# Reordering of the first FFN tile across all engines (second norm/quantise, last context add, maxima transpose), with the low-part subtraction split in the last tile

A Trainium2 kernel in raw Bass, reviewed for correctness before it was run.

## The reference

~~~python
import numpy as np
import jax
import jax.numpy as jnp
def _softmax(x, axis=-1):
    return jax.nn.softmax(x, axis=axis)
def _gelu(x):
    return jax.nn.gelu(x, approximate=True)
def _silu(x):
    return jax.nn.silu(x)
def _sigmoid(x):
    return jax.nn.sigmoid(x)
def _layernorm(x, axis=-1, eps=1e-05):
    m = jnp.mean(x, axis=axis, keepdims=True)
    v = jnp.var(x, axis=axis, keepdims=True)
    return (x - m) / jnp.sqrt(v + eps)
def _scatter_add(tgt, idx, src, axis=0):
    return tgt.at[idx].add(src)
def _segment_sum(src, seg, n):
    return jax.ops.segment_sum(src, seg, n)
kernel_name = 'mk_seq_postln_d1_jaxref_r2_4bfdb3'
def setup_inputs(seed: int=0):
    np.random.seed(seed)
    _w = jnp.asarray
    def _L0_attn_setup():
        import jax, jax.numpy as jnp
        import numpy as np
        NUM_HEADS = 16
        HIDDEN = 512
        HEAD = HIDDEN // NUM_HEADS
        key = jax.random.key(seed)
        k1, k2 = jax.random.split(key)
        embeddings = jax.random.normal(k1, (4, 1024, HIDDEN), dtype=jnp.float32)
        w_qkv = jax.random.normal(k2, (HIDDEN, 3 * HIDDEN), dtype=jnp.float32) * (1.0 / np.sqrt(HIDDEN))
        return {'embeddings': embeddings, 'w_qkv': w_qkv}
    _L0_attn_in = _L0_attn_setup()
    def _L0_ffn_setup():
        import jax, jax.numpy as jnp
        import numpy as np
        BLOCK = 16
        _GRID = jnp.array([0.0, 0.5, 1.0, 1.5, 2.0, 3.0, 4.0, 6.0], dtype=jnp.float32)
        _MID = jnp.array([0.25, 0.75, 1.25, 1.75, 2.5, 3.5, 5.0], dtype=jnp.float32)
        def fp4_quant_dequant(x):
            shape = x.shape
            xb = x.reshape(shape[:-1] + (shape[-1] // BLOCK, BLOCK))
            scale = jnp.max(jnp.abs(xb), axis=-1, keepdims=True) / 6.0
            scale = jnp.maximum(scale, jnp.float32(1e-12))
            xn = xb / scale
            idx = jnp.searchsorted(_MID, jnp.abs(xn))
            q = _GRID[idx] * jnp.sign(xn) * scale
            return q.reshape(shape)
        def fp4_linear(x, w):
            xq = fp4_quant_dequant(x)
            wq = fp4_quant_dequant(w)
            return jnp.einsum('bsk,nk->bsn', xq, wq)
        key = jax.random.key(seed)
        k1, k2, k3, k4 = jax.random.split(key, 4)
        H, I = (512, 1408)
        x = jax.random.normal(k1, (4, 2048, H), dtype=jnp.float32)
        w_gate = jax.random.normal(k2, (I, H), dtype=jnp.float32) * 0.02
        w_up = jax.random.normal(k3, (I, H), dtype=jnp.float32) * 0.02
        w_down = jax.random.normal(k4, (H, I), dtype=jnp.float32) * 0.02
        return {'x': x, 'w_gate': w_gate, 'w_up': w_up, 'w_down': w_down}
    _L0_ffn_in = _L0_ffn_setup()
    _d = {'L0_attn_embeddings': _L0_attn_in['embeddings'], 'L0_attn_w_qkv': _L0_attn_in['w_qkv'], 'L0_ffn_w_gate': _L0_ffn_in['w_gate'], 'L0_ffn_w_up': _L0_ffn_in['w_up'], 'L0_ffn_w_down': _L0_ffn_in['w_down']}
    _x0 = _d['L0_attn_embeddings']
    _d['L0_attn_embeddings'] = jax.random.normal(jax.random.fold_in(jax.random.key(seed), 1), (8, 1024, 512), dtype=_x0.dtype)
    del _x0
    return _d
def reference(L0_attn_embeddings, L0_attn_w_qkv, L0_ffn_w_gate, L0_ffn_w_up, L0_ffn_w_down):
    def _L0_attn_ref(embeddings, w_qkv):
        import jax, jax.numpy as jnp
        import numpy as np
        NUM_HEADS = 16
        HIDDEN = 512
        HEAD = HIDDEN // NUM_HEADS
        b, s, h = embeddings.shape
        result = embeddings @ w_qkv
        result = result.reshape(b, s, 3, NUM_HEADS, HEAD)
        q = jnp.transpose(result[:, :, 0], (0, 2, 1, 3))
        k = jnp.transpose(result[:, :, 1], (0, 2, 1, 3))
        v = jnp.transpose(result[:, :, 2], (0, 2, 1, 3))
        scores = jnp.einsum('bnqd,bnkd->bnqk', q, k) / jnp.sqrt(jnp.float32(h))
        probs = jax.nn.softmax(scores, axis=-1)
        ctx = jnp.einsum('bnqk,bnkd->bnqd', probs, v)
        out = jnp.transpose(ctx, (0, 2, 1, 3)).reshape(b, s, h)
        return out
    def _L0_ffn_ref(x, w_gate, w_up, w_down):
        import jax, jax.numpy as jnp
        import numpy as np
        BLOCK = 16
        _GRID = jnp.array([0.0, 0.5, 1.0, 1.5, 2.0, 3.0, 4.0, 6.0], dtype=jnp.float32)
        _MID = jnp.array([0.25, 0.75, 1.25, 1.75, 2.5, 3.5, 5.0], dtype=jnp.float32)
        def fp4_quant_dequant(x):
            shape = x.shape
            xb = x.reshape(shape[:-1] + (shape[-1] // BLOCK, BLOCK))
            scale = jnp.max(jnp.abs(xb), axis=-1, keepdims=True) / 6.0
            scale = jnp.maximum(scale, jnp.float32(1e-12))
            xn = xb / scale
            idx = jnp.searchsorted(_MID, jnp.abs(xn))
            q = _GRID[idx] * jnp.sign(xn) * scale
            return q.reshape(shape)
        def fp4_linear(x, w):
            xq = fp4_quant_dequant(x)
            wq = fp4_quant_dequant(w)
            return jnp.einsum('bsk,nk->bsn', xq, wq)
        gate = fp4_linear(x, w_gate)
        y = fp4_linear(x, w_up)
        h = jax.nn.silu(gate) * y
        return fp4_linear(h, w_down)
    x = L0_attn_embeddings
    x = _layernorm(x + _L0_attn_ref(x, L0_attn_w_qkv), axis=-1)
    x = _layernorm(x + _L0_ffn_ref(x, L0_ffn_w_gate, L0_ffn_w_up, L0_ffn_w_down), axis=-1)
    return x
_drawn_inputs = setup_inputs
def setup_inputs(seed=0):
    import zlib
    import numpy as np
    out = dict(_drawn_inputs(seed))
    spreads = {}
    factors = {}
    for name, (base, spread) in spreads.items():
        noise = np.random.default_rng([zlib.crc32(name.encode()), seed]).standard_normal(out[name].shape)
        drawn = base * np.exp(spread * noise) if base else spread * noise
        out[name] = jnp.asarray(drawn.astype(out[name].dtype))
    for name, factor in factors.items():
        out[name] = (out[name] * factor).astype(out[name].dtype)
    return out
~~~

## The kernel before

This version passed the check below.

Parts that the change does not touch are left out, as marked.

~~~python
import concourse.bass as bass
from concourse import mybir
from contextlib import ExitStack
F32 = mybir.dt.float32
BF16 = mybir.dt.bfloat16
F16 = mybir.dt.float16
U16 = mybir.dt.uint16
U32 = mybir.dt.uint32
ALU = mybir.AluOpType
ACT = mybir.ActivationFunctionType
AX_X = mybir.AxisListType.X
B, S, H, I = 8, 1024, 512, 1408
HEADS, HD = 16, 32
P = 128
TILES = S // P
KH, KI = H // P, I // P
GROUP = P // HD
GROUPS = HEADS // GROUP
PAIRS = HEADS // 2
BANK = 512
HALVES = S // BANK
SCALE = 1.0 / float(H) ** 0.5
EPS = 1e-5
BLK = 16
HI, LO = 0, 1
PRODUCTS = ((HI, HI), (HI, LO), (LO, HI))
Q_STACK, K_STACK = (HI, HI, LO), (HI, LO, HI)
STACK = len(Q_STACK) * HD
STACK_M = STACK + 2
PAIR_ROWS = 2 * HD + HD + 1
STACK_DMAS = len(Q_STACK) * GROUP
MAX_JOBS = 2 * TILES * HALVES
TILE_K = BANK // P
PROJ_JOBS = 6
CHUNKS = ((0, 512), (512, 512), (1024, I - 1024))
H_PIECES = (slice(0, I // 2), slice(I // 2, I))
ROUND = 1.5 * 2.0 ** 22
GAIN_X = 256.0
GAIN_W = 2.0 ** 13
BELOW = 1.0 - 2.0 ** -23
def projection(g):
    return [("proj", g, j) for j in range(PROJ_JOBS)]
def maxima_of(p):
    return [("max", p, n) for n in range(MAX_JOBS)] + [("neg", p, 0)]
PROJ_QUARTERS = {"proj": (0, 4), "proj_a": (0, 1), "proj_b": (1, 3), "proj_c": (3, 4)}
MAX_STEPS = (3, 5, 5, 5, 5, 5, 4, 0)
MAX_STEPS_LAST = (4, 5, 5, 5, 6, 3, 2, 0)
BEFORE_FFN = sum(MAX_STEPS_LAST) - 2
LAST_CTX = 5
def pair_jobs(p, t):
    ends = p == PAIRS - 1
    counts = MAX_STEPS_LAST if ends else MAX_STEPS
    m = [("max", p + 1, n) for n in range(sum(counts[:t]), sum(counts[:t + 1]))]
    if p % 2 == 0 and t < (PROJ_JOBS if p // 2 + 1 < GROUPS else PROJ_JOBS - 1):
        proj = [(kind, p // 2 + 1, t) for kind in ("proj_a", "proj_b", "proj_c")]
        return m[0:1], proj[0:1] + m[1:2] + proj[1:2] + m[2:3] + proj[2:3], m[3:4], m[4:]
    other = []
    if p > 0 and t == (2 if ends else TILES - 2):
        other += [("ctx", p - 1, 0)]
    if p > 0 and t == (3 if ends else TILES - 1):
        other += [("ctx", p - 1, 1)]
    if ends and t == LAST_CTX:
        other += [("ctx", p, 0)]
    if p == PAIRS - 3:
        other += [("xT", t, 0)]
    if t == TILES - 1 and not ends:
        other += [("neg", p + 1, 0)]
    if other:
        return m[0:1], m[1:2] + other, m[2:3], m[3:]
    return m[0:1], m[1:2], m[2:4], m[4:]
def first_jobs():
    proj = [(kind, GROUPS, PROJ_JOBS - 1) for kind in ("proj_a", "proj_b", "proj_c")]
    return proj[0:2] + [("xhT", 0, 0)] + proj[2:3]
def tile_jobs(i):
    if i == 0:
        m = [("max", PAIRS, n) for n in range(sum(MAX_STEPS_LAST), MAX_JOBS)]
        return m, [("ctx", PAIRS - 1, 1), ("neg", PAIRS, 0)], [], [("xhT", 1, 0)]
    parts = [("hT", i - 1, n) for n in range(len(CHUNKS))]
    return [], parts[0:1], parts[1:], [("xhT", i + 1, 0)] if i + 1 < TILES else [("hT", i, 0)]
def ffn_jobs():
    jobs = first_jobs()
    for i in range(TILES):
        for part in tile_jobs(i):
            jobs += part
    return jobs + [("hT", TILES - 1, 1), ("hT", TILES - 1, 2)]
class Ring:
    def __init__(self, jobs, first_group, first_pair):
        ended = [(kind.replace("proj_c", "proj"), a, j) for kind, a, j in jobs if kind not in ("proj_a", "proj_b")]
        self.number = {job: n for n, job in enumerate(ended)}
        self.slot, self.before = {}, {}
        self.first_group, self.first_pair = first_group, first_pair
        last_in, turn, held = [None, None], 0, None
        for kind, a, j in jobs:
            if kind == "proj_b":
                continue
            if kind == "proj_c":
                turn, held = 1 - held, None
                continue
            slot = turn if held is None else 1 - held
            job = ("proj" if kind == "proj_a" else kind, a, j)
            self.slot[self.number[job]], self.before[job] = slot, last_in[slot]
            last_in[slot] = job
            if kind == "proj_a":
                held = slot
# ... lines 105 to 111 left out
def post_ln_block(nc, x_in, w_qkv, w_gate, w_up, w_down, out):
    ctx = ExitStack()
    with ctx:
        def sb(name, shape, dt):
            return ctx.enter_context(nc.sbuf_tensor(name, shape, dt))
        def pb(name, shape, dt):
            return ctx.enter_context(nc.psum_tensor(name, shape, dt))
        sems = []
        def sem(name):
            s = ctx.enter_context(nc.semaphore(name))
# ... lines 122 to 132 left out
        xT = sb("xT", [P, 2, KH, S], BF16)
        x1 = sb("x1", [P, 4, H], F32)
        ident = sb("ident", [P, P], BF16)
        identf = sb("identf", [P, P], F32)
# ... lines 137 to 139 left out
        mx = sb("mx", [P, MAX_JOBS], F32)
        neg = sb("neg", [P, 2 * TILES], F32)
        neg2 = sb("neg2", [P, 2, 2 * TILES], BF16)
        negT = sb("negT", [2 * 2 * TILES, P], BF16)
# ... lines 144 to 154 left out
        WORDS = 10400
        arena = sb("arena", [P, WORDS], F32)
        def carve(at, n, dt):
            words = n if dt == F32 else n // 2
            ap = arena[:, at:at + words]
            return (ap if dt == F32 else ap.bitcast(dt)), at + words
        at = 0
        qs_odd, at = carve(at, GROUP * S, BF16)
# ... lines 163 to 187 left out
        hT = hT_f.rearrange("p (i n) -> p i n", n=P)
        xhT = xhT_f.rearrange("p (i n) -> p i n", n=P)
        sg = sg_f.rearrange("p (b n) -> p b n", b=2)
        x1_f = x1[:, :, :].rearrange("p b n -> p (b n)")
        raw = [x1_f[:, 0:2 * H], x1_f[:, 2 * H:4 * H], spare[:, 0:2 * H], spare[:, 2 * H:4 * H]]
        x_f = x[:, :, :].rearrange("p t n -> p (t n)")
# ... lines 194 to 198 left out
        SC = [pb(f"SC{h_}", [P, S], F32) for h_ in range(2)]
        CT = pb("CT", [P, S], F32)
        R = [pb(f"R{i}", [P, BANK], F32) for i in range(2)]
        GU = [(SC[i][:, 0:BANK], SC[i][:, BANK:S]) for i in range(2)]
        Y = [CT[:, 0:BANK], CT[:, BANK:S]]
        def kept(t):
            return x[:, t, :]
        def staged(t):
            return x1[:, t % 2, :]
        def pieces(i):
            cols = H_PIECES if i < TILES - 1 else [chunk_cols(c) for c in range(len(CHUNKS))]
            return [(len(H_PIECES) * i + n, c) for n, c in enumerate(cols)]
        def pieces_before(i, col):
            return len(H_PIECES) * i + sum(c.start < col for _, c in pieces(i))
        def chunk_cols(c):
            return slice(CHUNKS[c][0], CHUNKS[c][0] + CHUNKS[c][1])
# ... lines 215 to 245 left out
        rstd_done = sem("rstd_done")
        x1_done = sem("x1_done")
        rx_done = sem("rx_done")
        qx_done = sem("qx_done")
# ... lines 250 to 263 left out
        o_done = sem("o_done")
        stored = [sem("stored0"), sem("stored1")]
        qkv_loaded = [sem("qkv_loaded0"), sem("qkv_loaded1")]
        wqkv_hi = sem("wqkv_hi")
# ... lines 268 to 284 left out
        def quantise(link, src, z, width, gain_, scale, rounded, done, scale_free, known=None,
# ... lines 286 to 288 left out
            if known is None:
                link(nc.vector.tensor_reduce(am, blocks_of(src), AX_X, ALU.max, apply_absolute_value=True))
            else:
                am = known
            scale_free()
# ... lines 294 to 301 left out
            link(nc.vector.tensor_scalar(pp, pp, 1.0, ROUND, ALU.max, ALU.mult))
            link(nc.vector.tensor_tensor(z, z, pp, ALU.add))
            rounded_free()
            nc.vector.tensor_tensor(rounded, z, pp, ALU.subtract).then_inc(done, 1)
# ... lines 306 to 322 left out
        def scalar_ring(act, ring, x_of):
# ... lines 324 to 333 left out
            def projected(g, j):
                n, gi = ring.number[("proj", g, j)], ring.group(g)
                act.wait_ge(ring_full, n + 1)
                if j < 4:
# ... lines 338 to 340 left out
                    nc.scalar.activation(split[:, which, HI, half * BANK:(half + 1) * BANK], ring_of(ring, n)[:, :],
                                         ACT.Copy).then_inc(qk_hi, 1)
                else:
                    if gi >= 1:
                        act.wait_ge(pv_done, 2 * TILES * (g - 1))
# ... lines 346 to 350 left out
        def vector_ring(dve, link, ring, x_of):
# ... lines 352 to 362 left out
            def maximum(p, j):
# ... lines 364 to 366 left out
                if j == MAX_JOBS - 1:
                    dve.wait_ge(max_done, MAX_JOBS * (pi + 1))
                    link(nc.vector.tensor_reduce(neg[:, :], mx[:, :].rearrange("p (m k) -> p m k", k=HALVES),
                                                 AX_X, ALU.max, negate=True))
                    link(nc.vector.tensor_copy(neg2[:, HI, :], neg[:, :]))
                    nc.vector.tensor_tensor(neg2[:, LO, :], neg[:, :], neg2[:, HI, :],
                                            ALU.subtract).then_inc(neg_done, 1)
            def maxima_transposed(p):
                n, pi = ring.number[("neg", p, 0)], ring.pair(p)
                dve.wait_ge(ring_full, n + 1)
                if pi >= 1:
                    dve.wait_ge(m_loaded, 32 * pi)
                nc.vector.tensor_copy(negT[:, :], ring_of(ring, n)[0:4 * TILES, :].bitcast(BF16)[:, 0:P]).then_inc(negT_done, 1)
            return x_low, projected_low, maximum, maxima_transposed
        def tensor_ring(pe, ring):
            def take(job):
# ... lines 383 to 391 left out
                elif kind == "max":
                    pe.wait_ge(max_done, MAX_JOBS * ring.pair(a) + j + 1)
                elif kind == "neg":
                    pe.wait_ge(negT_done, ring.pair(a) + 1)
                elif kind == "ctx":
                    pe.wait_ge(ctx_done, 2 * a + j + 1)
                elif kind == "xhT":
# ... lines 399 to 403 left out
            def do(job):
# ... lines 405 to 444 left out
                elif kind == "neg":
                    pe.wait_ge(neg_done, ring.pair(a) + 1)
                    last = nc.tensor.transpose(ring_of(ring, n)[0:4 * TILES, :].bitcast(BF16)[:, 0:P],
                                               neg2[:, :, :].rearrange("p a m -> p (a m)"), ident[:, :])
                elif kind == "ctx":
                    pe.wait_ge(ctxT_done, a + 1 + (a == PAIRS - 1 and j == 1))
                    for i in range(TILES // 2):
# ... lines 452 to 458 left out
        DOWN_PARTS = (KI // 2 + 1, KI // 2)
        DOWN_ROUNDS = KH * len(DOWN_PARTS)
        ROUNDS = DOWN_ROUNDS + KI
        GU_BLOCKS = 2 * H // BLK
# ... lines 463 to 467 left out
        def round_width(r):
            return down_part(r)[2] * P if is_down(r) else 2 * H
        def parts_of(r):
            return w_hp[r % 2].bitcast(BF16 if is_down(r) else F16).rearrange("p (a n) -> p a n", a=2)
        def gate_up_tile(m):
            return (w_gate, w_up)[m // KI][m % KI * P:(m % KI + 1) * P, :]
        loads = []
        for n in range(KI):
            loads += [("round", n)] if n < DOWN_ROUNDS else []
            loads += [("max", n)]
        loads += [("round", r) for r in range(DOWN_ROUNDS, ROUNDS)]
# ... lines 479 to 485 left out
        with nc.Block() as block:
            @block.sync
            def _(sp):
# ... lines 489 to 493 left out
                def load_weights(n):
                    if n >= len(raw):
                        kind, r = loads[n - len(raw)]
                        sp.wait_ge(*((w_amax, r + 1) if kind == "max" else (rh_done, r + 1)))
                    kind, r = loads[n]
                    b = n % len(raw)
                    if kind == "round" and is_down(r):
                        m, first, tiles = down_part(r)
                        w = tiles * P // 2
                        for k in range(2):
                            c = first * P + k * w
                            sp.dma_start(raw[b][:, k * w:(k + 1) * w],
                                         w_down[m * P:(m + 1) * P, c:c + w]).then_inc(w_loaded[b], 16)
                    else:
                        n = r if kind == "max" else r - DOWN_ROUNDS
                        for k in range(2):
                            sp.dma_start(raw[b][:, k * H:(k + 1) * H], gate_up_tile(2 * n + k)).then_inc(w_loaded[b], 16)
# ... lines 511 to 565 left out
            def _(act):
# ... lines 567 to 573 left out
                def turned(r):
                    for n in range(2):
                        j = w_ring.number[("wT", r, n)]
                        act.wait_ge(ring_full, j + 1)
                        if is_down(r):
                            m, first, tiles = down_part(r)
                            nc.scalar.activation(wd[:, n * KI + first:n * KI + first + tiles, m * P:(m + 1) * P],
                                                 ring_16(w_ring, j, tiles), ACT.Copy).then_inc(wT_done, 1)
                        else:
                            c = (2 * (r - DOWN_ROUNDS) + n) * P
                            nc.scalar.activation(wgu[:, :, c:c + P], ring_16(w_ring, j, 2 * KH, F16),
# ... lines 585 to 604 left out
            def _(dve):
                link = linker(dve, chain)
                x_low, projected_low, maximum, maxima_transposed = vector_ring(dve, link, w_ring, kept)
                nc.vector.memset(ks_even[STACK:STACK_M, :, :], 1.0).then_inc(const_done, 1)
                nc.vector.memset(v_even[:, :, :, HD:HD + 1], 1.0).then_inc(const_done, 1)
                nc.vector.memset(CT[:, :], 0.0).then_inc(const_done, 1)
                def quantise_round(r):
# ... lines 612 to 621 left out
                    first = (r - DOWN_ROUNDS) * GU_BLOCKS
                    quantise(link, src[:, 0:w], src[:, 0:w], w, None if is_down(r) else w_gain,
                             w_sc[r % 2][:, 0:w // BLK], r_h[:, 0:w], rh_done, scale_free,
                             None if is_down(r) else amax_gu[:, first:first + GU_BLOCKS], rounded_free)
                for kind, r in loads[:load_number[("round", DOWN_ROUNDS)]]:
                    if kind == "round":
# ... lines 628 to 650 left out
                for j in range(MAX_JOBS):
                    maximum(PAIRS, j)
                maxima_transposed(PAIRS)
            @block.tensor
            def _(pe):
                take, do = tensor_ring(pe, w_ring)
                pe.wait_ge(const_done, 7)
                for r in range(ROUNDS):
# ... lines 659 to 664 left out
                    for n in range(2):
# ... lines 666 to 668 left out
                        if is_down(r):
                            tiles = down_part(r)[2]
                            for k in range(tiles):
                                last = nc.tensor.transpose(ring_16(w_ring, j, tiles)[:, k, :],
                                                           parts_of(r)[:, n, k * P:(k + 1) * P], ident[:, :])
                        else:
                            for i in range(2 * KH):
                                part, k = divmod(i, KH)
# ... lines 677 to 690 left out
        with nc.Fori(0, B) as b:
            x_next = x_in[(b + 1) % B, :, :].rearrange("(p t) n -> p t n", t=TILES)
            out_b = out[b, :, :].rearrange("(p t) n -> p t n", t=TILES)
            with nc.Block() as block:
                @block.sync
                def _(sp):
# ... lines 697 to 708 left out
                    def keep_x(i):
                        sp.wait_ge(x1_done, i + 1)
                        sp.dma_start(x[:, i, :], x_next[:, i, :]).then_inc(x_kept, 16)
                    def store(i):
                        sp.wait_ge(o_done, i + 1)
                        sp.dma_start(out_b[:, i, :], x1[:, i % 4, :]).then_inc(stored[i % 2], 16)
                    keep_x(0)
                    for i in range(TILES):
# ... lines 717 to 724 left out
                    for par in range(2):
                        sp.wait_ge(stored[par], 16 * TILES // 2)
                @block.gpsimd
                def _(pool):
# ... lines 729 to 731 left out
                    nc.gpsimd.memset(v[1][:, :, :, HD:HD + 1], 1.0).then_inc(ones_done, 1)
                    def add(p, n):
                        pool.wait_ge(ctx_done, 2 * p + n + 1)
                        rows = slice(n * TILES // 2, (n + 1) * TILES // 2)
                        xa = x[:, rows, p * 2 * HD:(p + 1) * 2 * HD]
                        nc.gpsimd.tensor_tensor(xa, xa, ctx_new[:, n, :, :], ALU.add).then_inc(added, 1)
                    for p in range(PAIRS):
                        add(p, 0)
                        if p + 1 < PAIRS:
                            add(p, 1)
                    norms = [0]
                    def inverse_deviation():
                        k = norms[0]
                        norms[0] += 1
                        pool.wait_ge(var_done, k + 1)
                        link(nc.gpsimd.tensor_scalar(var_eps[:, k % 2:k % 2 + 1], mv[:, k % 2, 1:2], EPS, None, ALU.add))
                        nc.gpsimd.tensor_tensor(rstd[:, k % 2:k % 2 + 1], var_eps[:, k % 2:k % 2 + 1],
                                                minus_half[:, :], ALU.pow).then_inc(rstd_done, 1)
                    def scale_x(i):
                        pool.wait_ge(rx_done, i + 1)
                        if i >= 1:
                            pool.wait_ge(xq_lo, i)
                        nc.gpsimd.tensor_tensor(blocks_of(q_x), blocks_of(r_x), spread(sc_x[:, :], H // BLK),
                                                ALU.mult).then_inc(qx_done, 1)
                    def scale_h(i, n):
                        k, cols = pieces(i)[n]
                        pool.wait_ge(rh_done, i + 1 + (n if i == TILES - 1 else 0))
                        if i >= 1:
                            pool.wait_ge(hq_lo, pieces_before(i - 1, cols.stop))
                        c = slice(cols.start // BLK, cols.stop // BLK)
                        nc.gpsimd.tensor_tensor(blocks_of(q_h[:, cols]), blocks_of(r_h[:, cols]),
                                                spread(sc_h[:, c], c.stop - c.start), ALU.mult).then_inc(qh_done, 1)
                    inverse_deviation()
                    scale_x(0)
                    inverse_deviation()
                    for i in range(TILES - 1):
                        scale_x(i + 1)
                        if i == 0:
                            add(PAIRS - 1, 1)
                        if i >= 2:
                            inverse_deviation()
                        if i + 2 < TILES:
                            inverse_deviation()
                        for n in range(len(H_PIECES)):
                            scale_h(i, n)
                    i = TILES - 1
                    for n, (k, cols) in enumerate(pieces(i)):
                        scale_h(i, n)
                        if n < 2:
                            pool.wait_ge(hq_hi, k + 1)
                            nc.gpsimd.tensor_tensor(hp[:, LO, cols], q_h[:, cols], hp[:, HI, cols],
                                                    ALU.subtract).then_inc(hq_lo_last, 1)
                    for _ in range(3):
                        inverse_deviation()
                @block.scalar
                def _(act):
                    x_high, x_transposed, projected = scalar_ring(act, ring, staged)
                    def context(p, cols, steps_done):
                        act.wait_ge(pv_done, steps_done)
                        if p >= 1:
                            act.wait_ge(ring_full, ring.full(("ctx", p - 1, 1)))
                        nc.scalar.activation(ctxT[0:PAIR_ROWS, cols], CT[0:PAIR_ROWS, cols], ACT.Copy).then_inc(ctxT_done, 1)
                    for s, (p, t) in enumerate(steps):
                        for hd in range(2):
                            act.wait_ge(scores_done, 2 * s + hd + 1)
                            if s >= 2:
                                act.wait_ge(pv_done, s - 1)
                            nc.scalar.activation(probs[:, s % 2, hd, :], SC[hd][:, :], ACT.Exp,
                                                 scale=SCALE).then_inc(exp_done, 1)
                        for place in pair_jobs(p, t):
                            for kind, g, j in place:
                                if kind == "proj_c":
                                    projected(g, j)
# ... lines 805 to 815 left out
                    def x_parts(i):
                        act.wait_ge(qx_done, i + 1)
                        if i >= 1:
                            act.wait_ge(ring_full, ring.full(("xhT", i - 1, 0)))
                        nc.scalar.activation(xp[:, HI, :], q_x, ACT.Copy).then_inc(xq_hi, 1)
                    def h_parts(i, n):
# ... lines 822 to 827 left out
                    def x_out(i):
                        n = ring.number[("xhT", i, 0)]
                        act.wait_ge(ring_full, n + 1)
                        if i >= 1:
                            act.wait_ge(gu_done, len(CHUNKS) * i)
                        nc.scalar.activation(xhT, ring_16(ring, n, 2 * KH, F16), ACT.Copy).then_inc(xhT_done, 1)
                    def h_out(i, c):
                        n = ring.number[("hT", i, c)]
                        act.wait_ge(ring_full, n + 1)
                        if i >= 1 and c == 0:
                            act.wait_ge(y_done, i)
                        nc.scalar.activation(hT[:, 2 * TILE_K * c:2 * TILE_K * c + 2 * chunk_tiles(c), :],
                                             ring_16(ring, n, 2 * chunk_tiles(c)), ACT.Copy).then_inc(hT_done, 1)
                    def silu(i, c):
                        k = len(CHUNKS) * i + c
                        act.wait_ge(gu_done, k + 1)
                        if k >= 2:
                            act.wait_ge(h_done, k - 1)
                        nc.scalar.activation(sg[:, k % 2, 0:CHUNKS[c][1]], GU[k % 2][0][:, 0:CHUNKS[c][1]],
                                             ACT.Silu, scale=un_gain).then_inc(silu_done, 1)
                    x_parts(0)
                    context(PAIRS - 1, slice(BANK, S), TILES * PAIRS)
                    x_out(0)
                    projected(GROUPS, PROJ_JOBS - 1)
                    for i in range(TILES):
                        silu(i, 0)
                        if i >= 1:
                            for n in range(len(H_PIECES)):
                                h_parts(i - 1, n)
                        silu(i, 1)
                        if i == 0:
                            x_parts(i + 1)
                        if i >= 1:
                            h_out(i - 1, 0)
                        silu(i, 2)
                        if i >= 1:
                            h_out(i - 1, 1)
                            h_out(i - 1, 2)
                        if 1 <= i < TILES - 1:
                            x_parts(i + 1)
                        if i < TILES - 1:
                            x_out(i + 1)
                    i = TILES - 1
                    h_parts(i, 0)
                    h_parts(i, 1)
                    h_out(i, 0)
                    h_parts(i, 2)
                    h_out(i, 1)
                    h_out(i, 2)
                @block.vector
                def _(dve):
                    link = linker(dve, chain)
                    x_low, projected_low, maximum, maxima_transposed = vector_ring(dve, link, ring, staged)
                    def context_out(p, n_):
                        n, k = ring.number[("ctx", p, n_)], 2 * p + n_
                        dve.wait_ge(ring_full, n + 1)
                        cols = ring_of(ring, n)[:, :].rearrange("p (t c) -> p t c", c=P)
                        link(nc.vector.reciprocal(rec[:, n_, :, :], cols[:, :, HD:PAIR_ROWS:2 * HD]))
                        if k >= 2:
                            dve.wait_ge(added, k - 1)
# ... lines 888 to 892 left out
                    for p, t in steps:
# ... lines 894 to 896 left out
                        for place in pair_jobs(p, t):
                            for kind, a, j in place:
                                if kind == "proj_c" and j < 4:
                                    projected_low(a, j)
                                elif kind == "max" and (p + 1 < PAIRS or j < BEFORE_FFN):
                                    maximum(a, j)
                                elif kind == "neg":
                                    maxima_transposed(a)
                                elif kind == "ctx":
                                    context_out(a, j)
                                elif kind == "xT" and 1 <= t < TILES - 1:
                                    x_low(t + 1)
                    norms = [0]
                    def moments(src):
# ... lines 911 to 914 left out
                        return k
                    def normalise(dst, src, k, done):
                        dve.wait_ge(rstd_done, k + 1)
                        dve.wait_ge(var_done, k + 1)
                        nc.vector.tensor_scalar(dst, src, mv[:, k % 2, 0:1], rstd[:, k % 2:k % 2 + 1],
                                                ALU.subtract, ALU.mult).then_inc(done, 1)
                    def quantise_x(i):
                        dve.wait_ge(x1_done, i + 1)
                        quantise(link, x1[:, i % 4, :], xn, H, GAIN_X, sc_x[:, :], r_x, rx_done,
                                 lambda: dve.wait_ge(qx_done, i) if i >= 1 else None)
                    def low_x(i):
                        dve.wait_ge(xq_hi, i + 1)
                        nc.vector.tensor_tensor(xp[:, LO, :], q_x, xp[:, HI, :], ALU.subtract).then_inc(xq_lo, 1)
                    def low_h(i, n):
                        k, cols = pieces(i)[n]
                        dve.wait_ge(hq_hi, k + 1)
# ... lines 931 to 942 left out
                        dve.wait_ge(silu_done, k + 1)
                        if i >= 1 and c == 0:
                            dve.wait_ge(rh_done, i)
                        nc.vector.scalar_tensor_tensor(h[:, first:first + w], GU[k % 2][1][:, 0:w], un_gain,
                                                       sg[:, k % 2, 0:w], ALU.mult, ALU.mult).then_inc(h_done, 1)
                    def add_ffn(i):
                        dve.wait_ge(y_done, i + 1)
                        nc.vector.tensor_tensor(x1[:, i % 4, :], Y[i % 2], x1[:, i % 4, :], ALU.add).then_inc(y_added, 1)
                    def second_moments(i):
                        dve.wait_ge(y_added, i + 1)
                        return moments(x1[:, i % 4, :])
                    def residual(i):
                        add_ffn(i)
                        return second_moments(i)
                    def second_norm(i, k):
                        normalise(x1[:, i % 4, :], x1[:, i % 4, :], k, o_done)
                    dve.wait_ge(added, 2 * PAIRS - 1)
                    k = moments(x[:, 0, :])
                    maximum(PAIRS, BEFORE_FFN)
                    normalise(x1[:, 0, :], x[:, 0, :], k, x1_done)
                    dve.wait_ge(stack_loaded, 32 * STACK_DMAS * GROUPS)
                    quantise_x(0)
                    maximum(PAIRS, BEFORE_FFN + 1)
                    low_x(0)
                    k = moments(x[:, 1, :])
                    for j in range(BEFORE_FFN + 2, MAX_JOBS):
                        maximum(PAIRS, j)
                    for i in range(TILES - 1):
                        gated(i, 0)
                        if i >= 1:
                            for n in range(len(H_PIECES)):
                                low_h(i - 1, n)
                        if i >= 3:
                            dve.wait_ge(stored[(i - 3) % 2], 16 * ((i - 3) // 2 + 1))
                        normalise(x1[:, (i + 1) % 4, :], x[:, i + 1, :], k, x1_done)
                        quantise_x(i + 1)
                        gated(i, 1)
                        if i >= 2:
                            k2 = residual(i - 2)
                        if i == 0:
                            low_x(i + 1)
                            context_out(PAIRS - 1, 1)
                            maxima_transposed(PAIRS)
                        gated(i, 2)
                        if i >= 1:
                            low_x(i + 1)
                        if i >= 2:
                            second_norm(i - 2, k2)
                        if i + 2 < TILES:
                            if i == 2:
                                dve.wait_ge(added, 2 * PAIRS)
                            k = moments(x[:, i + 2, :])
                        dve.wait_ge(h_done, len(CHUNKS) * (i + 1))
                        quantise_h(i, slice(0, I))
                    i = TILES - 1
                    for c in range(len(CHUNKS)):
                        gated(i, c)
                        if c == 1:
                            add_ffn(i - 2)
                        dve.wait_ge(h_done, len(CHUNKS) * i + c + 1)
                        quantise_h(i, chunk_cols(c))
                        if c == 0:
                            for n in range(len(H_PIECES)):
                                low_h(i - 1, n)
                    k2 = second_moments(i - 2)
                    low_h(i, 2)
                    second_norm(i - 2, k2)
                    k2 = residual(i - 1)
                    second_norm(i - 1, k2)
                    k2 = residual(i)
                    second_norm(i, k2)
                @block.tensor
                def _(pe):
                    take, do = tensor_ring(pe, ring)
                    def step_half(p, t, half):
                        if p < PAIRS - 1:
                            return t, half
                        return t % (TILES // 2) * 2 + half, t // (TILES // 2)
                    def scores(p, t, hd):
                        g, hl = p // 2, 2 * (p % 2) + hd
                        e = 2 * (p * TILES + t) + hd
                        if t == 0 and p >= 1:
                            pe.wait_ge(m_loaded, 32 * (ring.pair(p) + 1))
                        if p == 2 and t == 0 and hd == 0:
                            pe.wait_ge(ones_done, 2)
                        if e >= 2:
                            pe.wait_ge(exp_done, e - 1)
                        for half in range(HALVES):
                            key_tile, queries = step_half(p, t, half)
                            last = nc.tensor.matmul(SC[hd][:, half * BANK:(half + 1) * BANK],
                                                    ks[g % 2][0:STACK_M, hl, key_tile * P:(key_tile + 1) * P],
# ... lines 1034 to 1053 left out
                    def x_turn(i):
                        n = ring.number[("xhT", i, 0)]
                        take(("xhT", i, 0))
                        pe.wait_ge(xq_lo, i + 1)
                        for m in range(2 * KH):
# ... lines 1059 to 1062 left out
                    def h_turn(i, c):
                        n = ring.number[("hT", i, c)]
                        take(("hT", i, c))
                        if i == TILES - 1 and c < 2:
                            pe.wait_ge(hq_lo_last, c + 1)
                        else:
                            pe.wait_ge(hq_lo, len(H_PIECES) * (TILES - 1) + 1 if i == TILES - 1 else
                                       pieces_before(i, chunk_cols(c).stop))
                        tiles = chunk_tiles(c)
# ... lines 1072 to 1077 left out
                    def run(jobs):
                        for job in jobs:
                            if job[0] == "xhT":
                                x_turn(job[1])
                            elif job[0] == "hT":
                                h_turn(job[1], job[2])
                            else:
                                do(job)
                    for s, (p, t) in enumerate(steps):
                        places = pair_jobs(p, t)
                        if t == 0 and p >= 1:
# ... lines 1089 to 1094 left out
                            run(places[2])
                        else:
                            scores(p, t, 0)
                            run(places[0])
# ... lines 1099 to 1108 left out
                    def gate_up(i, c, which):
# ... lines 1110 to 1115 left out
                        for k in range(KH):
                            for m, (part_x, part_w) in enumerate(PRODUCTS):
                                last = nc.tensor.matmul(GU[kk % 2][which][:, 0:w], xhT[:, part_x * KH + k, :],
                                                        wgu[:, part_w * KH + k, which * I + first:which * I + first + w],
                                                        start=(k == 0 and m == 0), stop=(k == KH - 1 and m == 2))
# ... lines 1121 to 1159 left out
_INS = ['L0_attn_embeddings', 'L0_attn_w_qkv', 'L0_ffn_w_gate', 'L0_ffn_w_up', 'L0_ffn_w_down']
def kernel(**inputs):
# ... lines 1162 to 1167 left out
    for name in _INS:
        a = _np.ascontiguousarray(inputs[name])
        arrays[f"in_{name}_dram"] = a
        args.append(nc.dram_tensor(f"in_{name}_dram", a.shape, _mybir.dt.from_np(a.dtype), kind="ExternalInput").ap())
    args.append(nc.dram_tensor("out_0_dram", (B, S, H), F32, kind="ExternalOutput").ap())
# ... lines 1173 to 1176 left out
~~~

## The change

The change shortens the entry into the FFN and the hand-over to the second token tile. The second tile is normalised, quantised, split and transposed as early as possible in tile 0. The last attention context job and the transposed maxima for the next batch move to the end of tile 0, because neither is needed until later. In the last tile the first low-part subtraction moves ahead of the quantisation, so that the first transpose of the previous tile can start sooner.

~~~diff
--- before.py
+++ after.py
@@ -73,9 +73,9 @@
     return proj[0:2] + [("xhT", 0, 0)] + proj[2:3]
 def tile_jobs(i):
     if i == 0:
         m = [("max", PAIRS, n) for n in range(sum(MAX_STEPS_LAST), MAX_JOBS)]
-        return m, [("ctx", PAIRS - 1, 1), ("neg", PAIRS, 0)], [], [("xhT", 1, 0)]
+        return m, [], [("xhT", 1, 0)], [("ctx", PAIRS - 1, 1), ("neg", PAIRS, 0)]
     parts = [("hT", i - 1, n) for n in range(len(CHUNKS))]
     return [], parts[0:1], parts[1:], [("xhT", i + 1, 0)] if i + 1 < TILES else [("hT", i, 0)]
 def ffn_jobs():
     jobs = first_jobs()
@@ -765,16 +765,16 @@
                     scale_x(0)
                     inverse_deviation()
                     for i in range(TILES - 1):
                         scale_x(i + 1)
-                        if i == 0:
-                            add(PAIRS - 1, 1)
                         if i >= 2:
                             inverse_deviation()
                         if i + 2 < TILES:
                             inverse_deviation()
                         for n in range(len(H_PIECES)):
                             scale_h(i, n)
+                        if i == 0:
+                            add(PAIRS - 1, 1)
                     i = TILES - 1
                     for n, (k, cols) in enumerate(pieces(i)):
                         scale_h(i, n)
                         if n < 2:
@@ -853,11 +853,11 @@
                         silu(i, 0)
                         if i >= 1:
                             for n in range(len(H_PIECES)):
                                 h_parts(i - 1, n)
-                        silu(i, 1)
                         if i == 0:
                             x_parts(i + 1)
+                        silu(i, 1)
                         if i >= 1:
                             h_out(i - 1, 0)
                         silu(i, 2)
                         if i >= 1:
@@ -966,24 +966,26 @@
                     low_x(0)
                     k = moments(x[:, 1, :])
                     for j in range(BEFORE_FFN + 2, MAX_JOBS):
                         maximum(PAIRS, j)
+                    def first_norm(i):
+                        if i >= 4:
+                            dve.wait_ge(stored[i % 2], 16 * ((i - 4) // 2 + 1))
+                        normalise(x1[:, i % 4, :], x[:, i, :], k, x1_done)
+                        quantise_x(i)
                     for i in range(TILES - 1):
+                        if i == 0:
+                            first_norm(i + 1)
                         gated(i, 0)
-                        if i >= 1:
+                        if i == 0:
+                            low_x(i + 1)
+                        else:
                             for n in range(len(H_PIECES)):
                                 low_h(i - 1, n)
-                        if i >= 3:
-                            dve.wait_ge(stored[(i - 3) % 2], 16 * ((i - 3) // 2 + 1))
-                        normalise(x1[:, (i + 1) % 4, :], x[:, i + 1, :], k, x1_done)
-                        quantise_x(i + 1)
+                            first_norm(i + 1)
                         gated(i, 1)
                         if i >= 2:
                             k2 = residual(i - 2)
-                        if i == 0:
-                            low_x(i + 1)
-                            context_out(PAIRS - 1, 1)
-                            maxima_transposed(PAIRS)
                         gated(i, 2)
                         if i >= 1:
                             low_x(i + 1)
                         if i >= 2:
@@ -993,18 +995,22 @@
                                 dve.wait_ge(added, 2 * PAIRS)
                             k = moments(x[:, i + 2, :])
                         dve.wait_ge(h_done, len(CHUNKS) * (i + 1))
                         quantise_h(i, slice(0, I))
+                        if i == 0:
+                            context_out(PAIRS - 1, 1)
+                            maxima_transposed(PAIRS)
                     i = TILES - 1
                     for c in range(len(CHUNKS)):
                         gated(i, c)
                         if c == 1:
                             add_ffn(i - 2)
+                        if c == 0:
+                            low_h(i - 1, 0)
                         dve.wait_ge(h_done, len(CHUNKS) * i + c + 1)
                         quantise_h(i, chunk_cols(c))
                         if c == 0:
-                            for n in range(len(H_PIECES)):
-                                low_h(i - 1, n)
+                            low_h(i - 1, 1)
                     k2 = second_moments(i - 2)
                     low_h(i, 2)
                     second_norm(i - 2, k2)
                     k2 = residual(i - 1)
~~~

## The check

The check is the build for the chip, then a run in the instruction-level simulator with its race detector on. The run must end, and the outputs must be finite and agree with the reference within bounds. The ways it can end:

A. it passes
B. a data race: two accesses to the same memory (SBUF, PSUM or DRAM) that nothing orders, a PSUM bank conflict among them
C. a semaphore race: a wait that different increments can meet, or an increment or clear that is not ordered with a wait and can change what the wait sees
D. deadlock or hang: instructions wait on each other for ever, whether the build finds the cycle, the simulator stops, or the run times out
E. NaN or inf turns up in an output or on the way
F. wrong values: finite, but they differ from the reference by more than the check allows
G. a read of memory that was never written or still holds another tile's data, or an access out of bounds
H. the build refuses the kernel: no space, an operand or instruction that the hardware rules do not allow, or a check of the builder such as low-precision accumulation
I. the chip stops the program with an error

## The review, before the run

**Ring order and deadlock (largest risk).** The ring has two slots, and `take` waits for the consumer of the slot's previous job.
- After `first_jobs`, max 30 takes the slot of `xhT 0` and max 31 takes the slot of the projection. The old order then was ctx, neg, `xhT 1`. The new order is `xhT 1` (behind max 30), ctx (behind max 31), neg (behind `xhT 1`), `hT(0,0)` (behind ctx), `hT(0,1)` (behind neg).
- The new edge is neg waiting for `xhT_done` 2. `x_out(1)` waits for `gu_done >= 3`, so neg must come after `gate_up(0,2)` on TensorE.
- The call site of `places[3]` is not shown. For tile 7 it holds `("hT", 7, 0)`, whose `hq_lo_last` needs `h_parts(7,0)`. ScalarE issues that after `silu(7,2)`, so `places[3]` must already follow the last `gate_up`. No cycle.
- `xhT 1` needs `xq_lo` 2. The chain is `first_norm(1)`, `scale_x(1)`, `x_parts(1)`, `low_x(1)`. `x_parts(1)` follows only `silu(0,0)`, and `low_x(1)` follows only `gated(0,0)`. Both need only `gate_up(0,0)`. No cycle.
- `context_out(7,1)` and `maxima_transposed` wait for jobs behind `gate_up(0,2)`, which needs only `gated(0,0)`. GpSimd's `add(7,1)` waits for `ctx_done` 16 after both `scale_h(0,n)`. Nothing VectorE does before that point needs this add.
- Slots and `ring_full` numbers all come from `ffn_jobs()`, so every engine sees the same order.

**Sync engine.** `x1_done` 2, then `negT_done`, then `x1_done` 3 is the same relative order as before. Any store, keep or maxima-load order that worked still works.

**Counts.**
- `added` is 15 before the first moments and 16 after the moved add. The wait `added, 2 * PAIRS` at i = 2 precedes `moments(x[:, 4, :])`, the first read of rows 4..7. `keep_x(4)` comes later still.
- `context_out(7,1)` waits `added >= 14`, which covers `add(6,1)`, the last reader of `ctx_new[:, 1]`.
- The `var_done` order is unchanged, 16 on each side. `first_norm` reads the enclosing `k` at call time: 1 for tile 1, then the value from the previous trip.
- The `stored` wait with i' = i + 1 gives the same index and value. For tile 7 both forms give `stored[1] >= 32`.

**Buffers on tile 0.**
- `r_x` and `sc_x` are freed by `qx_done` 1, `q_x` by `xq_lo` 1, and `xp` by `ring_full` of `xhT 0`.
- The temporaries of `quantise_x(1)` are covered by `dve.wait_ge(x1_done, 2)`, which comes after every earlier VectorE user. `quantise_h(0)` is covered by `h_done` 3.
- `xhT` is overwritten only after `gu_done` 3.

**Last tile.** `low_h(6,0)` needs `h_parts(6,0)`, which sits behind `silu(7,0)` and `scale_h(6,0)`, both already reachable. `scale_h(7,0)` needs `hq_lo` 13 and `scale_h(7,1)` needs 14. The new order still gives 13, 14, then 15 for `low_h(7,2)`. `gated(7,1)` writes h columns 512..1023, while the open quantisation touches 0..511.

**PSUM.** The two ring banks still change hands only through `take`. `Y` and `GU` are untouched. Arithmetic and its operands are unchanged.

**Least trusted.** `ctxT`, `rec` and `ctx_new` now live past `quantise_h(0)` and `scale_h(0,n)`, and possibly `h_parts(0,n)`. Previously `context_out(7,1)` came before `quantise_h(0)` on VectorE, and the add came before `scale_h(0,n)` on GpSimd. If the arena layout, which is left out, lays these over `r_h`, `q_h` or `hp`, the removed order becomes a race. The `stack_loaded` wait before `quantise_x(0)` suggests that FFN scratch does alias attention buffers. The old code already kept `ctxT` and `ctx_new` alive across x scratch, `sg` and part of h, which makes separate storage the likelier reading.

Chances: A 0.70, B 0.13, C 0.02, D 0.08, E 0.01, F 0.03, G 0.01, H 0.01, I 0.01.

Forecast: A

## The result

The version passed the check.

## Which parts matter

Each of these was run through the same check:

- the change without its part at lines 77 to 77 (from `return m, [("ctx", PAIRS - 1, 1), ("neg", PAIRS, 0)], [], [("xhT", 1, `) of the kernel before: passed the check
- the change without its part at lines 769 to 777 (from `if i == 0:`) of the kernel before: passed the check
- the change without its part at lines 970 to 985 (from `for i in range(TILES - 1):`) of the kernel before: failed with a data race ("RaceCondition: Single-core race (core 0) / WRITE(ctx_new) without proper synchronization with prior op READ(ctx_new) which is Pool instruction #85, but this WRITE is only synchronized with Pool instructions through #80. / Prior Instruction I-2012 :  PL TensorTensor wait:S[ctx_done]>=16 out=[dt.float32@x_set+2496:[[4096, 128], [512, 4], [1, 64]]] in=[dt.float32@x_set+2496:[[4096, 128], [512, 4], [1, 64]], dt.float32@ctx_new_set+256:[[512, 128], [1, 256]]] op=AluOpType.add  update:S[added]++1")

## Why

**Ring order.** The ring has two slots, and `take` waits for the consumer of the job that last held the slot. `MAX_STEPS_LAST` sums to 30, so tile 0 holds `max` 30 and 31. The new order is max 30, max 31, `xhT 1`, ctx, neg.

By slot, `xhT 1` sits behind max 30, ctx behind max 31, and neg behind `xhT 1`. The new edge is that neg waits for `x_out(1)` on ScalarE. `x_out(1)` waits for `gu_done` 3 and for the transposes that need `xq_lo` 2.

In VectorE's code order, `low_x(1)` stands before `maxima_transposed(PAIRS)`. So the chain `low_x(1)`, `x_turn(1)`, `x_out(1)`, neg, `maxima_transposed` runs one way. A slip that placed `low_x(1)` behind `maxima_transposed` would close it into a cycle (not run).

The old tile-0 list also passed with the rest of the change in place. The ring reorder is therefore not needed to pass this check.

**Single use of `ctx_new[:, 1]`.** For pair 7, half 1, `k = 2 * p + n_` is 15, so `dve.wait_ge(added, k - 1)` waits for 14. The 14th add is `add(6, 1)`, the previous reader of that half. That wait is enough when `context_out(PAIRS - 1, 1)` is issued once per trip of the batch loop.

**What the failing run shows.** The part at lines 970 to 985 removes the old call of `context_out(PAIRS - 1, 1)`. The call after `quantise_h(i, slice(0, I))` belongs to a later hunk. Undoing only the part at lines 970 to 985 leaves two calls.

- The first call raises `ctx_done` to 16 and releases `add(PAIRS - 1, 1)`.
- The second call writes the same half and still asks only for `added` 14, while that add may be reading.
- The message names this reader: a Pool TensorTensor with `wait:S[ctx_done]>=16`.

Counting back from #85 in Pool's trip 0 gives `scale_h(0, 1)` 84, `scale_h(0, 0)` 83, the two instructions of `inverse_deviation` 82 and 81, and `scale_x(1)` 80, provided waits carry no number of their own. VectorE's `low_x(1)` reaches back to `scale_x(1)` through `xq_hi`, which fits "through #80". The run shows that this part and the later call belong together. It does not show that the old place was unsafe.

**The moved add.** `add(PAIRS - 1, 1)` now follows both `scale_h(0, n)` on GpSimd. It updates rows 4 to 7 of `x`. The first later reader is `moments(x[:, 4, :])` in trip 2, behind `dve.wait_ge(added, 2 * PAIRS)`. The add waits for `ctx_done` 16, and VectorE raises that at the end of trip 0, before it reaches that wait. The old place for the add also passed.

**Early `first_norm(1)`.** `k` is read when the function is called, so trip 0 uses the moments of `x[:, 1, :]`. The `stored` wait with `i - 4` and argument `i + 1` has the same index and value as the old `i - 3` form. `q_x` is held by `pool.wait_ge(xq_lo, i)`, and `xp` by `ring_full` of the previous `xhT`.

**Last tile.** `scale_h(7, 0)` needs `pieces_before(6, 512)`, which is 13, and `scale_h(7, 1)` needs 14. `low_h(6, 0)` and `low_h(6, 1)` still raise 13 and 14 in that order.

**Not settled.** No run without the ScalarE move, the inserted calls alone or the last-tile split is shown. The arena map for `r_h`, `q_h` and `hp`, and the call sites of `places` in the FFN, are left out. For these, the passing run is the evidence.

## On a chip

The pass says nothing about time, so whether tile 0 really becomes shorter on a chip rests on nothing shown. The Trainium skill, "VectorE: DVE Perf Modes", warns that a Vector instruction can read stale data from the one just before it when no semaphore stands between them. The moved `quantise_x` and `context_out` rely on `link` for that, and its body is left out.

## The review in hindsight

The forecast was right. What decided it was working out the slot order by number ("neg (behind `xhT 1`)") and then following `low_x(1)` and `x_out(1)` to show that no cycle closes, together with the `added` counts of 14, 15 and 16.

The least-trusted place was the possible overlay of `ctx_new` on FFN scratch. The message from the failed run prints `ctx_new_set` with a partition step of 512, while the arena's rows are 10400 words. That points to a tensor of its own and closes the doubt for `ctx_new`. `ctxT` and `rec` are covered only by the clean pass.

The review said that `added >= 14` covers `add(6,1)`, the last reader of that half. This is right here, and it rests on a condition the review did not spell out: `context_out(PAIRS - 1, 1)` is issued once per batch trip. The diff removes one call and inserts one, so the condition holds. The run with the part at lines 970 to 985 undone, which brings the old call back beside the new one, shows how much depends on that.

## What to carry to other kernels

When a call moves from one place to another, check that the removal and the insertion both happened and that the call still runs exactly once per trip. A semaphore wait whose count was worked out for one issue of a write need not hold a second copy of that write behind the reader of the first. When jobs of a two-slot ring are reordered, write out the new slot order, then follow what each new edge waits for through each engine's code order and check that the path does not come back to the waiting job. Runs with single parts undone can show which parts the check does not need; a failure may only mean that half of a move was undone.
